# A change to a kernel

A Trainium2 kernel in raw Bass. Each change is traced through the code before it is run; then its result is given, and at the end why.

## The kernel

This version passes the check below. Parts that the changes do not touch are left out, as marked.

~~~python
from contextlib import ExitStack
import concourse.bass as bass
from concourse import mybir
F32 = mybir.dt.float32
F16 = mybir.dt.float16
BF16 = mybir.dt.bfloat16
I32 = mybir.dt.int32
ALU = mybir.AluOpType
ACT = mybir.ActivationFunctionType
AX_X = mybir.AxisListType.X
AX_XY = mybir.AxisListType.XY
ENGINE = mybir.EngineType
P = 128
WIN = 20
FRONT = 12
SHIFT = 5
BACK = WIN - SHIFT
GROUP = 8
# ... lines 19 to 25 stand in the diff
CHUNK = 512
LN_EPS = 1e-5
BN_EPS = 1e-5
def gnn_resnorm_kernel(nc, x, src, dst, edge_attr, etype, norm, weight, w_comp, bias0,
                       eps, w1, b1, gamma, beta, w2, b2, out):
    N, F = x.shape
    E = src.shape[0]
    B = weight.shape[0]
    R = w_comp.shape[0]
    H = w1.shape[1]
    assert F == P and H == 2 * P and R == 32
    T = -(-E // P)
    U = T // UNIT
    GU = GROUP // UNIT
    COUPLES = U // 2
    FRESH = E - (T - 1) * P
    TQ = T // 4
    assert T == 4 * TQ and T % (GROUP * RING) == 0 and 0 < FRESH <= P
    GROUPS = T // GROUP
# ... lines 45 to 47 left out
    assert WIDES * WIDE <= NP and 4 * WIDE <= 512
    CHUNKS = N // CHUNK
    REST = N - CHUNKS * CHUNK
    CT = CHUNK // P
    assert CHUNKS % 2 == 0 and 0 < REST <= P
# ... lines 53 to 56 left out
    assert TQ == 8 * STEPS and 0 < MOST < TQ - 1 and EVEN < N and 32 * B <= 512
    HIGHS = -(-N // P)
    KEYS = HIGHS * WIN
    FAR = 4096.0
    PAIRS = GROUPS // PAIR
    BLOCKS = PAIRS // BLOCK
    PITCH = HIGHS * BACK + 1
    assert SHIFT <= FRONT <= BACK and PITCH % 2 == 0
    assert PAIR * GROUP * P <= 2048 and KEYS <= 512 and FAR > KEYS and BLOCKS % 2 == 1
    PU = PAIR * GU
    RU = RING * GU
    assert T == U * UNIT and 4 % UNIT == 0
    assert GROUPS == PAIR * PAIRS and PAIRS == BLOCK * BLOCKS and RING == PAIR * BLOCK and BLOCK * SPREAD <= 512
    assert U % 2 == 0 and GU == 4 and 2 * (B + 1) * WIN <= 512
    LOOPED = CHUNKS - 1
    FULLS = CHUNKS * CT
    SIDES = 6
    def done_unit(k):
        return -(-(k + 1) * CHUNK * E // (N * UNIT * P)) + 2
# ... lines 76 to 92 stand in the diff
    RUN_AT = {run[0]: n for n, run in enumerate(RUNS)}
    REACHED.append(LOOPED)
    LAST_RUNS = [(b, REACHED[b] * CT, HIGHS) for b in range(BLOCKS)]
    def run_bank(n):
# ... lines 97 to 109 stand in the diff
    with ExitStack() as ctx:
        def sb(name, shape, dt=F32):
            return ctx.enter_context(nc.sbuf_tensor(name, shape, dt))
        def sem(name):
            return ctx.enter_context(nc.semaphore(name))
        attrs = sb("attrs", [P, 2 * GROUP, F])
        weighted_flat = sb("weighted", [P, 2 * GROUP * B * WIN])
        WIDTHS, STARTS, KEY_WIDTHS = (WIN, BACK), (0, SHIFT), (FRONT, BACK)
        HALF = GROUP // 2
        def weighted_tiles(s, i):
            lo = s * HALF * B * sum(WIDTHS) + i * HALF * B * WIDTHS[0]
            return weighted_flat[:, lo:lo + HALF * B * WIDTHS[i]].rearrange("p (t b n) -> p t b n", b=B, n=WIDTHS[i])
        rows_a = attrs[0:TQ, :, :].rearrange("p (i q) f -> p i q f", q=4)
        rows_b = weighted_flat[0:TQ, :].rearrange("p (i q f) -> p i q f", q=4, f=F)
# ... lines 124 to 131 left out
        src_i = sb("src_i", [P, T], I32)
        rel_t = sb("rel_t", [P, T])
        norm_t = sb("norm_t", [P, T])
        key_t = sb("key_t", [P, T])
        base_row = sb("base_row", [1, GROUPS, 2, GU], I32)
# ... lines 137 to 139 left out
        coef = sb("coef", [P, T, B])
        coef_flat = coef[:, :, :].rearrange("p t b -> p (t b)")
        adj_flat = sb("adj_flat", [P, 2 * HIGHS * SPREAD], F16)
        assert 2 * HIGHS * SPREAD >= 20 * P + 2 * T + 32 * TQ
        adj_ring = adj_flat[:, 0:2 * HIGHS * SPREAD].rearrange("p (s n) -> p s n", s=2)
        assert B * WIDE <= B * F
        dst_t = adj_flat[:, 20 * P:20 * P + 2 * T].bitcast(F32)
        quad_hot = adj_flat[:, 0:16 * P].bitcast(BF16).rearrange("p (s e) -> p s e", s=4)
        quad_rows = adj_flat[0:TQ, 20 * P + 2 * T:20 * P + 2 * T + 32 * TQ]
        etype16_rows = adj_flat[0:TQ, 16 * P:20 * P].rearrange("p (q e) -> p q e", q=4)
        etype_rows = coef_flat[0:TQ, 0:4 * P].bitcast(I32).rearrange("p (q e) -> p q e", q=4)
        high_row, unit_row, step_row = (coef_flat[0:1, (8 + 2 * i) * P:(8 + 2 * i) * P + U] for i in range(3))
        assert U <= 2 * P
        etype_hot_flat = sb("etype_hot", [P, 26 * P])
        assert 26 * P >= N and 52 * P >= KEYRING * UNIT * PITCH
# ... lines 155 to 159 left out
        ident16 = sb("ident16", [P, P], F16)
        iota_key = sb("iota_key", [P, PITCH], F16)
        iota_win = sb("iota_win", [P, WIN])
        iota_wide = sb("iota_wide", [P, WIDE])
        wide_starts = sb("wide_starts", [P, WIDES])
        iota_col = sb("iota_col", [P, 1])
# ... lines 166 to 174 stand in the diff
        beta_col = sb("beta_col", [P, 2])
        b2_col = sb("b2_col", [P, 1])
        eps_col = sb("eps_col", [P, 1])
        one_eps = sb("one_eps", [P, 1])
        sums_flat = sb("sums_flat", [P, (B + 1) * NP + SPREAD])
        sums = sums_flat[:, 0:(B + 1) * NP].rearrange("p (b n) -> p b n", n=NP)
        key_hot = etype_hot_flat[:, 0:KEYRING * UNIT * PITCH // 2].bitcast(F16).rearrange("p (s t n) -> p s t n", t=UNIT, n=PITCH)
# ... lines 182 to 195 stand in the diff
            lo = s * HALF * sum(WIDTHS) + i * HALF * WIDTHS[0]
            return hot_flat[:, lo:lo + HALF * WIDTHS[i]].rearrange("p (t n) -> p t n", n=WIDTHS[i])
        wide_hot_sb = weighted_flat[:, B * F + 2 * H:B * F + 2 * H + WIDE]
        wide_weighted = weighted_flat[:, 0:B * WIDE] \
            .rearrange("p (b n) -> p b n", n=WIDE)
        node_stage = attrs[:, 0:2 * CT, :].rearrange("p (s t) f -> p s t f", s=2)
        layer_stage = attrs[:, 2 * CT:4 * CT, :].rearrange("p (s t) f -> p s (t f)", s=2)
        out_stage = gathered_flat[:, 0:HIGHS * F].rearrange("p (t f) -> p t f", f=F)
# ... lines 204 to 209 stand in the diff
                return sums[:, 2, CHUNK // 2 + c * F // 2:CHUNK // 2 + (c + 1) * F // 2].bitcast(BF16)
            return sums[:, 1 + c // 2, k * CHUNK + c % 2 * (CHUNK // 2):k * CHUNK + (c % 2 + 1) * (CHUNK // 2)].bitcast(BF16)
        def sums_rows(r, first, tiles):
            return sums[:, 3 + 2 * r:5 + 2 * r, first:first + tiles * SPREAD // 2].bitcast(F16)
        def flat_rows(flat, first, tiles):
            return flat[:, first:first + BLOCK * tiles * SPREAD // 2].bitcast(F16).rearrange("p (g n) -> p g n", g=BLOCK)
        RUN_WIDTH, LAST_WIDTH = 2 * CT * SPREAD // 2, (HIGHS - (LOOPED - 1) * CT) * SPREAD // 2
# ... lines 217 to 234 stand in the diff
        relu_stage = sums[:, 2:4, 0:2 * CHUNK].rearrange("p s (j n) -> p s j n", j=2)
        bn_part = sb("bn_part", [P, 2, CHUNKS + 1, 6])
        bn_mv = sb("bn_mv", [P, 2, 2])
# ... lines 238 to 242 left out
        ln_part = sb("ln_part", [P, 2, CT, 6])
        ln_mv = sb("ln_mv", [P, 2, CT, 2])
        ln_std = sb("ln_std", [P, 2, CT])
        ln_rstd = sb("ln_rstd", [P, 2, CT])
        ln_shift = sb("ln_shift", [P, 2, CT])
        psum = ctx.enter_context(nc.psum_tensor("psum", [P, 8, 512], F32))
# ... lines 249 to 256 left out
        def pair_counts(p):
            return adj_ring[:, p % 2, :].rearrange("p (h n) -> p h n", n=SPREAD)
# ... lines 259 to 264 left out
        weights_in = sem("weights_in")
# ... lines 266 to 287 left out
        gather_in = [sem(f"gather_in{i}") for i in range(RU)]
        attrs_in = [sem(f"attrs_in{i}") for i in range(2)]
        hot_ready = sem("hot_ready")
        select_ready = sem("select_ready")
        counts_mm = sem("counts_mm")
        sums_mm = sem("sums_mm")
        added = sem("added")
# ... lines 295 to 300 left out
        parts_ready = sem("parts_ready")
        side_ready = sem("side_ready")
        bases_mm = sem("bases_mm")
# ... lines 304 to 309 left out
        st_var = sem("st_var")
        st_std = sem("st_std")
        st_rstd = sem("st_rstd")
# ... lines 313 to 319 stand in the diff
        nbr_added = sem("nbr_added")
        round_done = [sem(f"round_done{r}") for r in range(2)]
        wide_slot = [sem(f"wide_slot{r}") for r in range(2)]
# ... lines 323 to 365 left out
        def chunk_pipeline(engine, *stages, order=None):
            def step(k, s):
                for lag in order or range(len(stages)):
                    stage = stages[lag]
                    if stage is None or isinstance(k, int) and not 0 <= k - lag <= CHUNKS:
                        continue
                    rest = isinstance(k, int) and k - lag == CHUNKS
# ... lines 373 to 375 left out
            for k in range(whole):
                step(k, k % 2)
            with engine.Fori(whole // 2, CHUNKS // 2) as i:
                for s in range(2):
                    step(i * 2 + s, s)
            for k in range(CHUNKS, CHUNKS + len(stages)):
                step(k, k % 2)
        def chunk_bank(k):
            return 5 if k == CHUNKS else 6
# ... lines 385 to 388 left out
        attr_tiles = edge_attr[0:(T - 1) * P, :].rearrange("(t p) f -> p t f", p=P)
        last_edges = slice(E - P, E)
        @block.sync
        def _(sp):
            for s in range(2):
                sp.sem_inc(x1_out[s], 16)
            def load_rows(rows, ap, signal, spare=None):
# ... lines 396 to 398 left out
                sp.dma_start(rows[TQ - 1:TQ, 0:3, :],
                             ap[(T - 4) * P:(T - 1) * P].rearrange("(t q e) -> t q e", q=3, e=P)).then_inc(signal, 16)
# ... lines 401 to 419 left out
            with sp.If(wide < 1):
                def load_attrs(g):
                    if g >= 2:
                        sp.wait_ge(sums_mm, (g - 1) * GU // 2)
                    lo = g % 2 * GROUP
                    own = GROUP - 1 if g + 1 == GROUPS else GROUP
                    sp.dma_start(attrs[:, lo:lo + own, :],
                                 attr_tiles[:, g * GROUP:g * GROUP + own, :]).then_inc(attrs_in[g % 2], 16)
                    if own < GROUP:
                        sp.dma_start(attrs[:, lo + own, :], edge_attr[last_edges, :]).then_inc(attrs_in[g % 2], 16)
                def store_adjacency(p):
                    sp.wait_ge(counts_added, (p + 1) * (PU - 1))
# ... lines 432 to 438 stand in the diff
                    else:
                        sp.dma_start(target[0:REST, :], rows_of(x, k, REST)).then_inc(rest_back, 16)
                def counts_of(b, first, last):
                    return adjacency[:, b * BLOCK:(b + 1) * BLOCK, first * SPREAD:last * SPREAD]
                def stored(b):
# ... lines 444 to 457 stand in the diff
                    if n >= LASTS:
                        sp.wait_ge(nbr_mm, NRUNS + 1 + n - LASTS + 1)
                    sp.dma_start(last_buffer(n), counts_of(b, first, last)).then_inc(last_in[n % LASTS], 16)
                load_attrs(0)
                load_attrs(1)
# ... lines 463 to 488 stand in the diff
                def load_attr(t, rows):
                    wait_alone(sp, wide_tile[0], t + 1)
                    sp.dma_start(attrs[:, 0, :], rows).then_inc(wide_attr, 16)
                with sp.Fori(0, T - 1) as t:
                    load_attr(t, edge_attr[bass.ds(t * P, P), :])
                load_attr(T - 1, edge_attr[last_edges, :])
# ... lines 495 to 500 left out
                def store_x1(i, k, s, n):
                    wait_alone(sp, x1_ready, (k + 2) * CT + len(tiles_of(n)))
# ... lines 503 to 505 left out
                with sp.Fori(0, CHUNKS // 2 - 1) as i:
# ... lines 507 to 509 left out
                load_x(CHUNKS, 0, REST)
                for s in range(2):
                    store_x1(CHUNKS // 2 - 1, CHUNKS - 2 + s, s, CHUNK)
                store_x1(CHUNKS // 2, CHUNKS, 0, REST)
                sp.wait_ge(x1_out[0], 16 * (CHUNKS // 2 + 2))
                sp.wait_ge(x1_out[1], 16 * (CHUNKS // 2 + 1))
            def store_out(k, s, n):
                wait_alone(sp, out_ready, (k + 2) * CT + len(tiles_of(n)))
                sp.dma_start(rows_of(out, k, n), out_stage[:, bass.ds(k * CT, CT), :] if n == CHUNK
                             else out_stage[0:n, k * CT, :]).then_inc(out_done, 16)
            chunk_pipeline(sp, store_out)
            sp.wait_ge(out_done, 16 * (CHUNKS + 1))
        @block.gpsimd
        def _(pool):
# ... lines 524 to 538 left out
            nc.gpsimd.iota(iota_key[:, :], [[1, PITCH]], base=0, channel_multiplier=0, **IMPRECISE).then_inc(const_ready, 1)
            nc.gpsimd.memset(zero_col[:, :], 0.0).then_inc(const_ready, 1)
            nc.gpsimd.memset(ln_eps_col[:, :], LN_EPS).then_inc(const_ready, 1)
            def gather_unit(u):
                if u >= RU:
                    pool.wait_ge(sums_mm, (u - RU) // 2 + 1)
                for t in range(u * UNIT, (u + 1) * UNIT):
                    pool.indirect_dma_start(
                        gathered[:, t % (RING * GROUP), :], None, x[:, :],
                        bass.IndirectOffsetOnAxis(src_i[:, t:t + 1], 0)).then_inc(gather_in[u % RU], 16)
            pool.wait_ge(src_i_ready, 1)
            for u in range(RU):
                gather_unit(u)
            wide = read_flag(pool, ENGINE.Pool)
            with pool.If(wide < 1):
                for u in range(RU, U):
                    gather_unit(u)
            with pool.Else():
                for s in range(RU):
                    pool.wait_ge(gather_in[s], 16 * UNIT)
                for r, table in enumerate((x, x1_table)):
                    if r == 1:
                        pool.wait_ge(x1_out[0], 16 * (CHUNKS // 2 + 2))
                        pool.wait_ge(x1_out[1], 16 * (CHUNKS // 2 + 1))
                    with pool.Fori(0, T) as t:
# ... lines 564 to 568 left out
        def _(act):
            act.sem_inc(agg_relu, 2)
            act.sem_inc(out_ready, 2 * CT)
# ... lines 572 to 577 left out
            nc.scalar.activation(sums_flat[:, :], zero_col[:, 0:1].to_broadcast([P, (B + 1) * NP + SPREAD]),
                                 ACT.Copy).then_inc(zeroed, 1)
            act.dma_start(bias0_col[:, :], bias0.rearrange("(p a) -> p a", a=1)).then_inc(weights_in, 16)
            act.dma_start(b2_col[:, :], b2.rearrange("(p a) -> p a", a=1)).then_inc(weights_in, 16)
            for col, vec in ((b1_col, b1), (gamma_col, gamma), (beta_col, beta)):
                for j in range(2):
                    act.dma_start(col[:, j:j + 1],
# ... lines 585 to 594 stand in the diff
                                             zero_col[:, 0:1].to_broadcast([P, size]), ACT.Copy)
                if j == GROUP - 1:
                    piece.then_inc(adj_zeroed, 1)
            def copy_counts(u):
                p, j = u // PU, u % PU
                if u % GU == 0:
                    offsets = nc.values_load_multi_w_load_instructions(
                        base_row[0:1, u // GU, 1, :], engines=(ENGINE.Activation,), min_val=0, max_val=SPREAD - WIN,
                        skip_runtime_bounds_check_because="the flag says so")[1]
                    places[:] = offsets
# ... lines 605 to 607 left out
                else:
                    act.wait_ge(counts_copied, u)
                    if u > SIDES:
                        act.wait_ge(counts_added, (u - SIDES) - (u - SIDES) // PU)
                act.wait_ge(counts_mm, u + 1)
                if j == 0:
                    nc.scalar.activation(target[:, :, 0:WIN], counts, ACT.Copy).then_inc(counts_copied, 1)
                else:
                    nc.scalar.activation(side[:, u % SIDES, :].unsqueeze(2), counts[:, :, 0:1],
                                         ACT.Copy).then_inc(side_ready, 1)
                    nc.scalar.activation(target[:, :, bass.ds(places[u % GU] + 1, WIN - 1)], counts[:, :, 1:WIN],
                                         ACT.Copy).then_inc(counts_copied, 1)
            def keep_agg(k, n):
                act.wait_ge(bases_mm, k + 1)
                nc.scalar.activation(chunk_row(0, k)[:, 0:n], psum[:, chunk_bank(k), 0:n], ACT.Relu,
                                     bias=bias0_col[:, 0:1]).then_inc(agg_kept, 1)
            def chunk_deviations(k, n):
                c, rows = len(tiles_of(n)), min(n, P)
                act.wait_ge(st_var, k * CT + c)
                nc.scalar.activation(ln_std[0:rows, k % 2, 0:c], ln_mv[0:rows, k % 2, 0:c, 1], ACT.Sqrt,
                                     bias=ln_eps_col[0:rows, 0:1]).then_inc(st_std, 1)
            def keep_x1_columns(k, n):
                act.wait_ge(x1_back, k + 1)
                nc.scalar.activation(x1_t[:, k * CHUNK:k * CHUNK + n], psum[:, chunk_bank(k), 0:n],
                                     ACT.Copy).then_inc(x1_kept, 1)
            places = [None] * GU
            with act.If(wide < 1):
                act.wait_ge(coef_ready, STEPS)
                for j in range(GROUP):
                    zero_adjacency(0, j)
                for u in range(U):
# ... lines 639 to 645 left out
                    for k in range(LOOPED):
                        if u == FIRST[k] + 4:
                            keep_agg(k, CHUNK)
                        if u == FIRST[k] + 9:
# ... lines 650 to 658 stand in the diff
                for k, n in late_chunks:
                    chunk_deviations(k, n)
                for k, n in late_chunks:
                    keep_x1_columns(k, n)
            def wide_slots(r):
                for s in range(RU):
                    act.wait_ge(gather_in[s], 16 * UNIT)
                with act.Fori(0, T) as t:
# ... lines 667 to 673 left out
            def deviations(r):
                def stage(k, s, n):
                    c, rows = len(tiles_of(n)), min(n, P)
                    act.wait_ge(ln_var[r], k * CT + c)
                    nc.scalar.activation(ln_std[0:rows, s, 0:c], ln_mv[0:rows, s, 0:c, 1], ACT.Sqrt,
                                         bias=ln_eps_col[0:rows, 0:1]).then_inc(ln_std_ready[r], 1)
                return stage
            def keep_x1(k, s, n):
                act.wait_ge(x1_turned, k + 3)
                nc.scalar.activation(x1_t[:, span(k, n)], psum[:, 4 + s, 0:n], ACT.Copy).then_inc(x1_t_ready, 1)
# ... lines 684 to 690 stand in the diff
            act.wait_ge(weights_in, 16 * 12)
            def keep_hidden(k, s, n):
                act.wait_ge(hidden_mm, k + 1)
# ... lines 694 to 705 left out
            def normalise_out(k, s, n):
                act.wait_ge(shift_ready, k + 1)
                for i, rows in tiles_of(n):
                    nc.scalar.activation(out_stage[0:rows, bass.ds(k * CT + i, 1), :].rearrange("p t f -> p (t f)"),
# ... lines 710 to 714 left out
        def _(pe):
# ... lines 716 to 719 left out
            def turn(rows, bank):
                turned_rows = psum[:, bank, 0:T].rearrange("p (t q) -> p q t", q=4)
# ... lines 722 to 738 left out
            for place, col in ((0, base_col), (U, high_col)):
                unit_rows = psum[0:1, 4, place:place + U].rearrange("p (t h) -> p h t", h=2)
# ... lines 741 to 749 left out
            nc.tensor.matmul(psum[0:1, 4, 2 * U:2 * U + 8], ones_col[:, :], beyond[:, :],
                             start=True, stop=True).then_inc(turned, 1)
            def coefficient_products(k):
# ... lines 753 to 759 left out
                tiles = psum[:, 7 - c % 2 * 7, k % 2 * 16 * B:(k % 2 + 1) * 16 * B].rearrange("p (j q b) -> p q j b", q=4, b=B)
# ... lines 761 to 773 left out
            def narrow_sums():
                pe.wait_ge(coef_ready, STEPS)
                def sums_of_unit(u):
                    g, s, w = u // GU, u // GU % 2, u // 2
                    pe.wait_ge(gather_in[u % RU], (u // RU + 1) * 16 * UNIT)
                    if u % GU == 0:
                        pe.wait_ge(attrs_in[s], (g // 2 + (2 if g + 1 == GROUPS else 1)) * 16)
                        pe.wait_ge(select_ready, g + 1)
                    if u % 2 == 0 and w >= 3:
                        pe.wait_ge(added, 2 * (w - 2))
                    ps = unit_psum(u)
                    for i in range(UNIT):
                        nc.tensor.matmul(ps[:, 0:B, STARTS[i]:STARTS[i] + WIDTHS[i]],
                                         gathered[:, (u * UNIT + i) % (RING * GROUP), 0:F],
                                         weighted_tiles(s, i)[:, u % GU, :, :],
                                         start=(i == 0), stop=(i == UNIT - 1))
                    for i in range(UNIT):
                        j = (u * UNIT + i) % GROUP
                        last = nc.tensor.matmul(ps[:, B, STARTS[i]:STARTS[i] + WIDTHS[i]], attrs[:, s * GROUP + j, :],
                                                hot_tiles(s, i)[:, u % GU, :],
                                                start=(i == 0), stop=(i == UNIT - 1))
                    if u % 2:
                        last.then_inc(sums_mm, 1)
                def counts_of_unit(u):
# ... lines 798 to 800 left out
                    for i in range(UNIT):
                        source = key_hot[:, u % KEYRING, i, 0:HIGHS * KEY_WIDTHS[i]].rearrange("p (h n) -> p h n", h=HIGHS)
                        for lo, hi in ((0, FRONT), (FRONT, WIN)):
                            if STARTS[i] < hi and lo < STARTS[i] + KEY_WIDTHS[i]:
                                lo = max(lo, STARTS[i])
                                last = nc.tensor.matmul(adj_counts(u)[:, :, lo:hi], low_hot[:, u % KEYRING, i, :],
                                                        source[:, :, lo - STARTS[i]:hi - STARTS[i]],
                                                        start=(i == 0), stop=(i == UNIT - 1 and hi == WIN))
                    last.then_inc(counts_mm, 1)
                def bases(k, n, first, last):
                    bank = psum[:, chunk_bank(k), 0:n]
                    for b in range(first, last):
                        product = nc.tensor.matmul(bank, w_base[:, b, :], sums[:, b, k * CHUNK:k * CHUNK + n],
                                                   start=(b == 0), stop=(b == B - 1))
                    if last == B:
                        product.then_inc(bases_mm, 1)
# ... lines 817 to 822 left out
                def turn_norm(k, n):
                    pe.wait_ge(st_norm, k * CT + len(tiles_of(n)))
# ... lines 825 to 827 left out
                    last.then_inc(x1_back, 1)
                def block_products(bank, buffer, first, last):
                    counts = buffer.rearrange("p g (h n) -> p g h n", n=SPREAD)
                    for h in range(first, last):
                        k, i = h // CT, h % CT
                        rows = REST if k == CHUNKS else P
                        for c in range(3):
                            product = nc.tensor.matmul(psum[:, bank, 0:BLOCK * SPREAD],
                                                       x1_part(k, c)[0:rows, i * F:(i + 1) * F],
                                                       counts[0:rows, :, h - first, :], start=(h == first and c == 0),
# ... lines 838 to 853 stand in the diff
                    for k in range(LOOPED):
                        step = u - FIRST[k]
                        if step == 0:
                            pe.wait_ge(added, done_unit(k))
                            own_bank = [m for m in range(runs_before(u // 2)) if run_bank(m) == 6]
                            if own_bank:
                                pe.wait_ge(nbr_added, BLOCK * (own_bank[-1] + 1))
                        if 0 <= step < 4:
                            bases(k, CHUNK, 2 * step, 2 * step + 2)
                        if step == 5:
                            turn_back(k, CHUNK)
                        if step == 13:
                            turn_norm(k, CHUNK)
# ... lines 867 to 878 stand in the diff
                turn_norm(CHUNKS, REST)
                pe.wait_ge(parts_ready, CHUNKS + 1)
                for n, (b, first, last) in enumerate(LAST_RUNS):
                    pe.wait_ge(last_in[n % LASTS], 16 * (n // LASTS + 1))
                    if n >= 4:
                        pe.wait_ge(nbr_added, BLOCK * (NRUNS + 1 + n - 3))
                    block_products(n % 4, last_buffer(n), first, last)
            def wide_round(r):
                with pe.Fori(0, T) as t:
# ... lines 888 to 890 left out
                    with pe.Fori(0, WIDES) as w:
                        if r == 0:
                            pe.wait_ge(wide_select, t * WIDES + w + 1)
                            for h in range(B // 4):
                                nc.tensor.matmul(psum[:, h, 0:4 * WIDE], gathered[:, 0, 0:F],
# ... lines 896 to 898 left out
                        else:
                            pe.wait_ge(wide_hot[r], t * WIDES + w + 1)
                            last = nc.tensor.matmul(wide_psum(B), gathered[:, 0, 0:F], wide_hot_sb[:, :],
# ... lines 902 to 908 left out
            def through_bases(k, s, n):
                pe.wait_ge(agg_relu, k + 1)
                for b in range(B):
                    last = nc.tensor.matmul(psum[:, s, 0:n], w_base[:, b, :], sums[:, b, span(k, n)],
# ... lines 913 to 918 left out
            def turn_x1(k, s, n):
                pe.wait_ge(x1_ready, (k + 2) * CT + len(tiles_of(n)))
# ... lines 921 to 927 left out
            with pe.Else():
                wide_round(0)
                pe.wait_ge(round_done[0], 1)
                pe.wait_ge(weights_in, 16 * 12)
                chunk_pipeline(pe, through_bases, turn_agg, turn_x1)
                wide_round(1)
            pe.wait_ge(weights_in, 16 * 12)
# ... lines 935 to 950 left out
            def turn_out(k, s, n):
                pe.wait_ge(out_t_ready, k + 3)
                pe.wait_ge(out_ready, k * CT + CT)
# ... lines 954 to 956 left out
        def _(dve):
            steps = [0]
            def link(instruction):
                steps[0] += 1
                instruction.then_inc(prep, 1)
                dve.wait_ge(prep, steps[0])
# ... lines 963 to 966 left out
            dve.sem_inc(x1_ready, 2 * CT)
# ... lines 968 to 974 left out
            nc.vector.tensor_copy(src_i[:, :], psum[:, 0, 0:T]).then_inc(src_i_ready, 1)
# ... lines 976 to 1031 left out
            def weight_hot(g, s):
# ... lines 1033 to 1038 left out
                last.then_inc(select_ready, 1)
# ... lines 1040 to 1043 left out
            nc.vector.tensor_copy(norm_t[:, :], psum[:, 0, 0:T]).then_inc(norm_ready, 1)
# ... lines 1045 to 1104 left out
            def keys_hot(u):
                if u >= KEYRING:
                    dve.wait_ge(counts_mm, u - KEYRING + 1)
# ... lines 1108 to 1115 left out
            def chunk_residual(k, n):
# ... lines 1117 to 1128 left out
                dve.wait_ge(st_stats, k * CT + c)
# ... lines 1130 to 1141 left out
            def chunk_split(k, n, half):
# ... lines 1143 to 1145 left out
                if half == 0:
                    dve.wait_ge(st_norm, k * CT + c)
# ... lines 1148 to 1150 left out
                else:
# ... lines 1152 to 1154 left out
                    nc.vector.tensor_tensor(part[2], rest, part[1], ALU.subtract).then_inc(parts_ready, 1)
            def chunk_own(k, n):
                dve.wait_ge(x1_kept, k + 1)
# ... lines 1158 to 1160 left out
            def block_bases(b):
                return nc.values_load_multi_w_load_instructions(
                    base_row[0:1, :, 0, :].rearrange("p (g h) j -> p g h j", h=PAIR)[:, b * BLOCK:(b + 1) * BLOCK, 0, 0],
                    engines=(ENGINE.DVE,), min_val=0,
                    max_val=N - 1, skip_runtime_bounds_check_because="bases are node numbers")[1]
            def add_block(n, bank, firsts):
                dve.wait_ge(nbr_mm, n + 1)
                for j in range(BLOCK):
                    window = sums_flat[:, bass.ds(firsts[j] + B * NP, SPREAD)]
                    if BLOCK * n + j:
                        dve.wait_ge(nbr_added, BLOCK * n + j)
                    nc.vector.tensor_tensor(window, psum[:, bank, j * SPREAD:(j + 1) * SPREAD], window,
                                            ALU.add).then_inc(nbr_added, 1)
            def narrow_sums():
                for u in range(KEYRING - 1):
                    keys_hot(u)
                def shared_column(u, share):
# ... lines 1178 to 1183 left out
                    nc.vector.tensor_tensor(shared, side[:, u % SIDES, :].unsqueeze(2), shared, ALU.add).then_inc(counts_added, 1)
                waiting = []
                for w in range(COUPLES):
                    g = 2 * w // GU
                    if w % 2 == 0:
                        places = nc.values_load_multi_w_load_instructions(
                            base_row[0:1, g, :, :].rearrange("p h j -> p (h j)"), engines=(ENGINE.DVE,), min_val=0,
# ... lines 1191 to 1196 stand in the diff
                    for k in range(LOOPED):
                        if w == FIRST[k] // 2 + 9:
                            dve.wait_ge(own_added, k + 1)
                    for j in range(2):
                        u = 2 * w + j
                        window = sums[:, :, bass.ds(places[u % GU], WIN)]
# ... lines 1203 to 1216 stand in the diff
                    waiting = [(2 * w + j, shares[(2 * w + j) % GU]) for j in range(2)]
                    for k in range(LOOPED):
                        if w == FIRST[k] // 2 + 3:
                            chunk_residual(k, CHUNK)
                        if w == FIRST[k] // 2 + 5:
                            chunk_norm(k, CHUNK)
                            chunk_split(k, CHUNK, 0)
                        if w == FIRST[k] // 2 + 6:
                            chunk_split(k, CHUNK, 1)
                        if w == FIRST[k] // 2 + 8:
                            dve.wait_ge(added, 2 * w + 2)
                            dve.wait_ge(nbr_added, BLOCK * runs_before(w))
                            chunk_own(k, CHUNK)
                    if w % 2 == 1 and g + 2 < GROUPS:
# ... lines 1231 to 1235 left out
                dve.wait_ge(added, U)
                if COUPLES - 1 in RUN_AT:
                    add_block(RUN_AT[COUPLES - 1], run_bank(RUN_AT[COUPLES - 1]), block_bases(RUNS[-1][1]))
                late_chunks = ((CHUNKS - 1, CHUNK), (CHUNKS, REST))
# ... lines 1240 to 1245 left out
                add_block(NRUNS, 7, block_bases(BLOCKS - 1))
                dve.wait_ge(nbr_added, BLOCK * (NRUNS + 1))
                for k, n in late_chunks:
                    chunk_own(k, n)
                dve.wait_ge(own_added, CHUNKS + 1)
                for n, (b, first, last) in enumerate(LAST_RUNS):
                    add_block(NRUNS + 1 + n, n % 4, block_bases(b))
                dve.wait_ge(nbr_added, BLOCK * (NRUNS + 1 + BLOCKS))
            def wide_round(r):
                adds = 2 if r == 0 else 1
                with dve.Fori(0, T) as t:
# ... lines 1257 to 1276 left out
                dve.wait_ge(wide_add[r], T * WIDES * adds + 1)
                dve.sem_inc(round_done[r], 1)
            def statistics(r, k, s, n, source):
                for i, rows in tiles_of(n):
                    nc.vector.bn_stats(ln_part[0:rows, s, i, :], source(i, rows)).then_inc(ln_stats[r], 1)
                wait_alone(dve, ln_stats[r], k * CT + len(tiles_of(n)))
# ... lines 1283 to 1292 left out
            def first_residual(k, s, n):
# ... lines 1294 to 1298 left out
                nc.vector.tensor_tensor(node_stage[0:rows, s, 0:c, :],
                                        psum[0:rows, 2 + s, 0:c * P].rearrange("p (t f) -> p t f", f=F),
# ... lines 1301 to 1305 left out
                normalise(0, k, s, n, tile, tile, x1_ready)
            def add_own(k, s, n):
                dve.wait_ge(x1_t_ready, k + 3)
# ... lines 1309 to 1315 stand in the diff
                dve.sem_inc(round_done[1], 1)
            with dve.Else():
                wide_round(0)
                chunk_pipeline(dve, first_residual, first_norm, order=(1, 0))
                chunk_pipeline(dve, add_own)
                dve.wait_ge(own_added, CHUNKS + 1)
# ... lines 1322 to 1328 left out
            dve.wait_ge(bn_step, 2 * (CHUNKS + 1))
# ... lines 1330 to 1346 left out
            def second_shift(k, s, n):
                c, top = len(tiles_of(n)), min(n, P)
                dve.wait_ge(ln_std_ready[1], k + 1)
                dve.wait_ge(out_ready, k * CT + CT)
# ... lines 1351 to 1358 left out
def kernel(**inputs):
# ... lines 1360 to 1365 left out
    for name in _INS:
# ... lines 1367 to 1370 left out
        args.append(nc.dram_tensor(f"in_{name}_dram", a.shape, _mybir.dt.from_np(a.dtype), kind="ExternalInput").ap())
    args.append(nc.dram_tensor("out_0_dram", inputs['x'].shape, _mybir.dt.float32, kind="ExternalOutput").ap())
# ... lines 1373 to 1375 left out
~~~

## The check

Each version is built for the chip and then run in the instruction-level simulator with its race detector on. The run must end, and the outputs must be finite and agree with the reference within bounds. A version can fail by a data race, a semaphore race, a deadlock, NaN or inf, wrong values, a read of memory that it has not written, or a refusal by the build. The simulator fills memory that was never written with NaN and refuses most reads of bytes that still belong to an earlier tile.

## Change 1, to the kernel above

~~~diff
--- before.py
+++ after.py
@@ -19,7 +19,7 @@
 UNIT = 2
 RING = 4
 PAIR = 2
-KEYRING = 4
+KEYRING = 6
 SLOTS = 4
 SPREAD = 144
 BLOCK = 2
@@ -76,17 +76,38 @@
     FIRST = [-(-(done_unit(k) + 4) // 2) * 2 for k in range(LOOPED)]
     STRIDE = done_unit(1) - done_unit(0)
     assert FIRST[-1] + 20 < U and all(done_unit(k) == done_unit(0) + k * STRIDE for k in range(LOOPED))
+    NEARS, FARS, COEFS = 2, 2, 5
+    RUN_TILES = CT * SPREAD
+    FREE_COEF = -(-RUN_TILES // (GROUP * B))
+    LEAD = 3
+    def split_step(k):
+        return (FIRST[k] // 2 + 8) // 2
+    def block_step(b):
+        return BLOCK * PAIR * b + (5 if b < BLOCKS - 2 else 4)
+    def places_for(chunks):
+        places = [(i, split_step(chunks - 1)) for i in range(NEARS)]
+        places += [(NEARS + i, split_step(2)) for i in range(FARS)]
+        if chunks == 1:
+            places = [(NEARS + FARS + i, (i + 1) * FREE_COEF - 2) for i in range(COEFS)] + places
+        return places
     def plan_runs():
-        runs, reached = [], [0] * (BLOCKS - 1)
+        runs, reached, used = [], [0] * (BLOCKS - 1), {}
         for w in range(COUPLES):
             held = any(first - 2 <= 2 * w + 1 <= first + 15 for first in FIRST)
             ready = sum(2 * w >= first + 16 for first in FIRST)
-            best = max((min(2, ready - reached[b]) if w >= 8 * b + 12 else 0, -b) for b in range(BLOCKS - 1))
-            if best[0] <= 0 or held and w % 2:
+            best = max((min(2, ready - reached[b]) if w >= 2 * block_step(b) + (5 if b < BLOCKS - 2 else 6) else 0, -b) for b in range(BLOCKS - 1))
+            if held and w % 2:
                 continue
-            b = -best[1]
-            runs.append((w, b, reached[b], reached[b] + best[0]))
-            reached[b] += best[0]
+            for chunks in range(best[0], 0, -1):
+                b = -best[1]
+                steps = [(max(opens, -(-used.get(place, 0) // 2), block_step(b)), i, place)
+                         for i, (place, opens) in enumerate(places_for(chunks))]
+                step, _, place = min(steps)
+                if 2 * step + 2 + LEAD <= w:
+                    runs.append((w, b, reached[b], reached[b] + chunks, place, step))
+                    reached[b] += chunks
+                    used[place] = w
+                    break
         return runs, reached
     RUNS, REACHED = plan_runs()
     NRUNS = len(RUNS)
@@ -97,13 +118,8 @@
         return 6 + (RUNS[n][0] + 1) % 2
     def runs_before(w):
         return sum(run[0] < w for run in RUNS)
-    def run_ring(n):
-        return 4 if 2 * RUNS[n][0] >= FIRST[2] + 16 else 2
-    RUN_BUF = []
-    for n in range(NRUNS):
-        RUN_BUF.append((RUN_BUF[-1] + 1) % run_ring(n) if n else 0)
     def run_uses(n):
-        return [m for m in range(n) if RUN_BUF[m] == RUN_BUF[n]]
+        return [m for m in range(n) if RUNS[m][4] == RUNS[n][4]]
     assert HIGHS * SPREAD % GROUP == 0
     adjacency = nc.dram_tensor("adjacency", (P, PAIRS, HIGHS * SPREAD), F16, kind="Internal").ap()
     x1_table = nc.dram_tensor("x1_table", (N, F), F32, kind="Internal").ap()
@@ -166,9 +182,6 @@
         own_col = sb("own_col", [P, 1])
         zero_col = sb("zero_col", [P, 1])
         ln_eps_col = sb("ln_eps_col", [P, 1])
-        assert 2 * H <= (T - RING * GROUP) * B
-        w1_sb = coef_flat[:, 0:H]
-        w2_sb = coef_flat[:, H:2 * H].rearrange("p (j o) -> p j o", j=2)
         bias0_col = sb("bias0_col", [P, 1])
         b1_col = sb("b1_col", [P, 2])
         gamma_col = sb("gamma_col", [P, 2])
@@ -182,14 +195,20 @@
         x1_t = sums[:, B - 1, 0:N]
         gathered_flat = sb("gathered_flat", [P, RING * GROUP * (F + P // 2)])
         gathered = gathered_flat[:, 0:RING * GROUP * F].rearrange("p (t f) -> p t f", f=F)
-        low_hot = gathered_flat[:, RING * GROUP * F:RING * GROUP * F + KEYRING * UNIT * P // 2].bitcast(F16) \
+        LOW_AT = KEYRING * UNIT * PITCH // 2
+        assert LOW_AT + KEYRING * UNIT * P // 2 <= 26 * P
+        low_hot = etype_hot_flat[:, LOW_AT:LOW_AT + KEYRING * UNIT * P // 2].bitcast(F16) \
             .rearrange("p (s t n) -> p s t n", t=UNIT, n=P)
-        LOW = RING * GROUP * F + KEYRING * UNIT * P // 2
+        LOW = RING * GROUP * F
+        W_AT = LOW + T
+        SIDE_AT = W_AT + B * F
+        OUT_AT = SIDE_AT + SIDES * HIGHS // 2 + 1
+        assert OUT_AT + 2 * H <= RING * GROUP * (F + P // 2)
         low_t = gathered_flat[:, LOW:LOW + T]
-        w_base = gathered_flat[:, LOW + T:LOW + T + B * F].rearrange("p (b o) -> p b o", b=B)
-        side = gathered_flat[:, LOW + T + B * F:LOW + T + B * F + SIDES * HIGHS // 2].bitcast(F16) \
-            .rearrange("p (s h) -> p s h", h=HIGHS)
-        assert LOW + T + B * F + SIDES * HIGHS // 2 <= RING * GROUP * (F + P // 2)
+        w_base = gathered_flat[:, W_AT:W_AT + B * F].rearrange("p (b o) -> p b o", b=B)
+        side = gathered_flat[:, SIDE_AT:SIDE_AT + SIDES * HIGHS // 2].bitcast(F16).rearrange("p (s h) -> p s h", h=HIGHS)
+        w1_sb = gathered_flat[:, OUT_AT:OUT_AT + H]
+        w2_sb = gathered_flat[:, OUT_AT + H:OUT_AT + 2 * H].rearrange("p (j o) -> p j o", j=2)
         src_slots = sb("src_slots", [P, RING * GROUP], I32)
         hot_flat = sb("hot", [P, 2 * GROUP * WIN])
         def hot_tiles(s, i):
@@ -204,6 +223,8 @@
         x_stage = gathered_flat[:, HIGHS * F:HIGHS * F + 2 * CHUNK].rearrange("p (s t f) -> p s t f", s=2, f=F)
         attrs_flat = attrs[:, :, :].rearrange("p t f -> p (t f)")
         def chunk_row(r, k):
+            if k == CHUNKS - 1 and r == 1:
+                return attrs_flat[:, CHUNK:2 * CHUNK]
             return sums[:, 3 + r, k * CHUNK:(k + 1) * CHUNK] if k < CHUNKS else attrs_flat[:, r * P:(r + 1) * P]
         def x1_part(k, c):
             if k == CHUNKS:
@@ -217,18 +238,23 @@
         assert RUN_WIDTH <= 2 * CHUNK and 2 * RUN_WIDTH <= 3 * CHUNK
         assert all(HIGHS - first <= HIGHS - (LOOPED - 1) * CT for _, first, _ in LAST_RUNS)
         assert 2 * RUN_WIDTH + 2 * LAST_WIDTH <= LOOPED * CHUNK
+        assert 4 * LAST_WIDTH <= T * B and COEFS * RUN_TILES <= T * B
         assert 6 * LAST_WIDTH <= RING * GROUP * F and 2 * LAST_WIDTH <= 2 * GROUP * B * WIN
         assert BLOCK * LOOPED * CT * SPREAD // 2 <= 26 * P
         def run_buffer(n):
-            place = RUN_BUF[n]
-            return sums_rows(place % 2, place // 2 * RUN_WIDTH, (RUNS[n][3] - RUNS[n][2]) * CT)
-        LASTS = 8
+            place, tiles = RUNS[n][4], (RUNS[n][3] - RUNS[n][2]) * CT
+            if place >= NEARS + FARS:
+                return flat_rows(coef_flat, (place - NEARS - FARS) * RUN_TILES, tiles)
+            return sums_rows(place % 2, place // 2 * RUN_WIDTH, tiles)
+        LASTS = 10
         def last_buffer(n):
             tiles, place = LAST_RUNS[n][2] - LAST_RUNS[n][1], n % LASTS
             if place < 4:
                 return sums_rows(place % 2, 2 * RUN_WIDTH + place // 2 * LAST_WIDTH, tiles)
-            if place < 7:
-                return flat_rows(gathered_flat, (place - 4) * 2 * LAST_WIDTH, tiles)
+            if place < 6:
+                return flat_rows(coef_flat, (place - 4) * 2 * LAST_WIDTH, tiles)
+            if place < 9:
+                return flat_rows(gathered_flat, (place - 6) * 2 * LAST_WIDTH, tiles)
             return flat_rows(weighted_flat, 0, tiles)
         row_buffer = flat_rows(etype_hot_flat, 0, LOOPED * CT)
         hidden = sums[:, 0:2, 0:N]
@@ -313,7 +339,7 @@
         st_norm = sem("st_norm")
         x1_back = sem("x1_back")
         x1_kept = sem("x1_kept")
-        run_in = [sem(f"run_in{i}") for i in range(4)]
+        run_in = [sem(f"run_in{i}") for i in range(NEARS + FARS + COEFS)]
         last_in = [sem(f"last_in{i}") for i in range(LASTS)]
         row_in = sem("row_in")
         nbr_mm = sem("nbr_mm")
@@ -432,7 +458,10 @@
                     sp.dma_start(adjacency[:, p:p + 1, :].rearrange("p g n -> p (g n)"),
                                  adj_ring[:, p % 2, :]).then_inc(adj_out[p % 2], 16)
                 def load_rows_of_x(k):
-                    sp.wait_ge(bases_mm, k + 1)
+                    if k < LOOPED:
+                        sp.wait_ge(bases_mm, k + 1)
+                    else:
+                        sp.wait_ge(sums_mm, COUPLES - GU // 2)
                     target = chunk_row(1, k)
                     if k < CHUNKS:
                         sp.dma_start(target.rearrange("p (t f) -> p t f", f=F), rows_of(x, k, CHUNK)).then_inc(rows_back, 16)
@@ -444,14 +473,17 @@
                     for i in range(2):
                         sp.wait_ge(adj_out[i], 16 * (b + 1))
                 def load_run(n):
-                    w, b, first, last = RUNS[n]
+                    w, b, first, last, place, step = RUNS[n]
                     stored(b)
-                    chunks = 3 if run_ring(n) == 4 else last
-                    sp.wait_ge(x1_back, chunks)
-                    sp.wait_ge(parts_ready, chunks)
+                    if place >= NEARS + FARS:
+                        sp.wait_ge(select_ready, (place - NEARS - FARS + 1) * FREE_COEF)
+                    else:
+                        chunks = 3 if place >= NEARS else last - first
+                        sp.wait_ge(x1_back, chunks)
+                        sp.wait_ge(parts_ready, chunks)
                     if run_uses(n):
                         sp.wait_ge(nbr_mm, run_uses(n)[-1] + 1)
-                    sp.dma_start(run_buffer(n), counts_of(b, first * CT, last * CT)).then_inc(run_in[RUN_BUF[n]], 16)
+                    sp.dma_start(run_buffer(n), counts_of(b, first * CT, last * CT)).then_inc(run_in[place], 16)
                 def load_last(n):
                     b, first, last = LAST_RUNS[n]
                     stored(b)
@@ -463,26 +495,27 @@
                 for g in range(GROUPS):
                     if g + 2 < GROUPS:
                         load_attrs(g + 2)
-                    if g % PAIR == PAIR - 1:
-                        store_adjacency(g // PAIR)
+                    for n in range(NRUNS):
+                        if RUNS[n][5] == g:
+                            load_run(n)
                     for k in range(LOOPED):
                         if g == (FIRST[k] + 3) // GU:
                             load_rows_of_x(k)
-                    for w in (2 * g + 3, 2 * g + 4):
-                        if w in RUN_AT:
-                            load_run(RUN_AT[w])
+                    if g % PAIR == PAIR - 1:
+                        store_adjacency(g // PAIR)
                 sp.wait_ge(x1_back, LOOPED)
                 sp.wait_ge(parts_ready, LOOPED)
+                load_rows_of_x(CHUNKS - 1)
+                load_rows_of_x(CHUNKS)
                 for n in range(4):
                     load_last(n)
+                sp.wait_ge(counts_mm, U)
+                stored(BLOCKS - 1)
+                sp.dma_start(row_buffer, counts_of(BLOCKS - 1, 0, LOOPED * CT)).then_inc(row_in, 16)
                 sp.wait_ge(sums_mm, COUPLES)
+                sp.wait_ge(nbr_mm, NRUNS)
                 for n in range(4, LASTS):
                     load_last(n)
-                load_rows_of_x(CHUNKS - 1)
-                load_rows_of_x(CHUNKS)
-                stored(BLOCKS - 1)
-                sp.wait_ge(counts_mm, U)
-                sp.dma_start(row_buffer, counts_of(BLOCKS - 1, 0, LOOPED * CT)).then_inc(row_in, 16)
                 for n in range(LASTS, BLOCKS):
                     load_last(n)
             with sp.Else():
@@ -585,10 +618,9 @@
                                   vec[j * P:(j + 1) * P].rearrange("(p a) -> p a", a=1)).then_inc(weights_in, 16)
             act.dma_start(eps_col[:, :], eps.partition_broadcast(P)).then_inc(weights_in, 16)
             act.dma_start(w_base, weight.rearrange("b i o -> i b o")).then_inc(weights_in, 16)
+            act.dma_start(w1_sb, w1[:, :]).then_inc(weights_in, 16)
+            act.dma_start(w2_sb, w2.rearrange("(j p) o -> p j o", p=P)).then_inc(weights_in, 16)
             wide = read_flag(act, ENGINE.Activation)
-            def load_weights():
-                act.dma_start(w1_sb, w1[:, :]).then_inc(weights_in, 16)
-                act.dma_start(w2_sb, w2.rearrange("(j p) o -> p j o", p=P)).then_inc(weights_in, 16)
             def zero_adjacency(s, j):
                 size = HIGHS * SPREAD // GROUP
                 piece = nc.scalar.activation(adj_ring[:, s, j * size:(j + 1) * size],
@@ -650,9 +682,6 @@
                             chunk_deviations(k, CHUNK)
                         if u == FIRST[k] + 14:
                             keep_x1_columns(k, CHUNK)
-                    if u == U - RU:
-                        act.wait_ge(select_ready, GROUPS - RING)
-                        load_weights()
                 late_chunks = ((CHUNKS - 1, CHUNK), (CHUNKS, REST))
                 for k, n in late_chunks:
                     keep_agg(k, n)
@@ -684,7 +713,6 @@
             with act.If(wide > 0):
                 wide_slots(0)
                 act.wait_ge(round_done[0], 1)
-                load_weights()
                 act.wait_ge(weights_in, 16 * 12)
                 chunk_pipeline(act, relu_agg, deviations(0), keep_x1)
                 wide_slots(1)
@@ -838,16 +866,16 @@
                                                        stop=(h == last - 1 and c == 2))
                     product.then_inc(nbr_mm, 1)
                 def run_products(n):
-                    w, b, first, last = RUNS[n]
-                    pe.wait_ge(run_in[RUN_BUF[n]], 16 * (len(run_uses(n)) + 1))
+                    w, b, first, last, place, step = RUNS[n]
+                    pe.wait_ge(run_in[place], 16 * (len(run_uses(n)) + 1))
                     pe.wait_ge(parts_ready, last)
                     before = [m for m in range(n) if run_bank(m) == run_bank(n)]
                     if before:
                         pe.wait_ge(nbr_added, BLOCK * (before[-1] + 1))
                     if run_bank(n) == 6:
-                        pe.wait_ge(x1_kept, last)
+                        pe.wait_ge(x1_kept, sum(start <= 2 * w for start in FIRST))
                     block_products(run_bank(n), run_buffer(n), first * CT, last * CT)
-                pe.wait_ge(weights_in, 16 * 10)
+                pe.wait_ge(weights_in, 16 * 12)
                 for u in range(U):
                     sums_of_unit(u)
                     counts_of_unit(u)
@@ -867,12 +895,15 @@
                     if u % 2 and u // 2 in RUN_AT:
                         run_products(RUN_AT[u // 2])
                 pe.wait_ge(added, U)
-                pe.wait_ge(nbr_added, BLOCK * NRUNS)
+                own_bank = [m for m in range(NRUNS) if run_bank(m) == 6]
+                if own_bank:
+                    pe.wait_ge(nbr_added, BLOCK * (own_bank[-1] + 1))
                 bases(CHUNKS - 1, CHUNK, 0, B)
                 pe.wait_ge(counts_copied, U)
                 bases(CHUNKS, REST, 0, B)
                 turn_back(CHUNKS - 1, CHUNK)
                 turn_back(CHUNKS, REST)
+                pe.wait_ge(nbr_added, BLOCK * NRUNS)
                 pe.wait_ge(row_in, 16)
                 block_products(7, row_buffer, 0, LOOPED * CT)
                 turn_norm(CHUNKS - 1, CHUNK)
@@ -1191,6 +1222,8 @@
                             max_val=N - 1, skip_runtime_bounds_check_because="bases are node numbers")[1]
                         shares = [nc.s_assert_within(place, 0, SPREAD - WIN, skip_runtime_bounds_check_because=
                                                      "the flag says so") for place in places[GU:2 * GU]]
+                    if w - 1 in RUN_AT:
+                        firsts = block_bases(RUNS[RUN_AT[w - 1]][1])
                     dve.wait_ge(sums_mm, w + 1)
                     if runs_before(w - 1) > runs_before(w - 2):
                         dve.wait_ge(nbr_added, BLOCK * runs_before(w - 1))
@@ -1203,14 +1236,13 @@
                         if u:
                             dve.wait_ge(added, u)
                         nc.vector.tensor_tensor(window, unit_psum(u), window, ALU.add).then_inc(added, 1)
-                    if w - 1 in RUN_AT:
-                        n = RUN_AT[w - 1]
-                        firsts = block_bases(RUNS[n][1])
-                        dve.wait_ge(added, 2 * w + 2)
-                        add_block(n, run_bank(n), firsts)
                     for u in (2 * w + KEYRING - 1, 2 * w + KEYRING):
                         if u < U:
                             keys_hot(u)
+                    if w - 1 in RUN_AT:
+                        n = RUN_AT[w - 1]
+                        dve.wait_ge(added, 2 * w + 2)
+                        add_block(n, run_bank(n), firsts)
                     for u, share in waiting:
                         if u % PU:
                             shared_column(u, share)
@@ -1309,7 +1341,7 @@
                 total = sums[:, B, span(k, n)]
                 nc.vector.scalar_tensor_tensor(total, x1_t[:, span(k, n)], one_eps[:, 0:1], total,
                                                ALU.mult, ALU.add).then_inc(own_added, 1)
-            dve.wait_ge(weights_in, 16 * 10)
+            dve.wait_ge(weights_in, 16 * 12)
             link(nc.vector.tensor_scalar(one_eps[:, :], eps_col[:, :], 1.0, None, ALU.add))
             with dve.If(wide < 1):
                 narrow_sums()
~~~

### Trace

1. The diff, in order.
   - KEYRING goes 4→6.
   - `plan_runs` now gives each run a place and a load step. Places 0-1 and 2-3 are in sums; places 4-8 are in coef.
   - `run_uses` goes by place. w1/w2 leave coef for gathered_flat. low_hot moves to etype_hot_flat, and low_t, w_base and side shift.
   - `chunk_row(1, CHUNKS-1)` moves to attrs. LASTS goes 8→10, with two buffers in coef. run_in has 9 semaphores.
   - SP gets new waits and a new order. The w1/w2 DMAs are issued early, and weights_in waits become 16*12.
   - The bank 6 wait on x1_kept changes. PE's tail waits change. On DVE, `block_bases` moves up and `add_block` moves below `keys_hot`.

2. Sizes. Planes up to 6 and `x1_t` in plane B-1, with `2*(B+1)*WIN <= 512`, fit B=8. `COEFS*RUN_TILES` = 5*576 = 2880 <= 8T needs T >= 360. The adj_flat assert with HIGHS=25 gives 7200 >= 2560+10T, so T <= 464. With BLOCKS odd, T=416: U=208, COUPLES=104, GROUPS=52, BLOCKS=13, CHUNKS=6, LOOPED=5. FIRST is then about 40, 74, 108, 142, 176 (stride 34). N and E are not printed, so these are inferred.

3. Layout. LOW_AT = 6*2*376/2 = 2256, plus 768 = 3024 <= 3328. In gathered_flat (6144): low_t 4096, w_base 4512, side 5536 (75 used), w1 at 5612, w2 ending at 6124. All fit without overlap. Total SBUF does not grow.

4. Could low_hot in etype_hot_flat overwrite one-hots still being read? `keys_hot` starts in DVE's `narrow_sums`, where key_hot already overwrites the same tensor after coefficient work. The exact coefficient lines are left out. Ring reuse: at w, `keys_hot` makes 2w+5 and 2w+6 and waits counts_mm 2w and 2w+1. The prologue makes 0..4, w=0 makes 5 and 6 (6 waits counts_mm 1), and w=100 makes 205 and 206. No unit is missed. `sums_mm` w+1 comes from unit 2w+1, after the counts of 2w, so no cycle forms.

5. x_stage spans 3200..4224 and now overlaps low_t[0:128]. It serves the wide branch. Whether `wide_round` reads low_t is left out, and the visible narrow path does not use x_stage.

6. Does the plan keep every REACHED at 4 or more, as the assert asks? By hand, w=28 takes b0 in coef0 at step 7 (19<=28). w=33 takes b1 in coef0 at step 14, and w=34 takes b2 in near0 at step 14. In the middle, w=63 gives b6 two chunks in near0 at step 29 (63<=63), and w=79 and 80 give b8 four. w=88 and 90 give b9 four; 92 and 94 bring b6 and b7 to four. w=96 and 97 give b10 four. w=102 (near0, step 48) and w=103 (near1, step max(48,49)=49, 103<=103) give b11 four. The assert holds, and the last step 49 is < 52.

7. Coef places. Place 4 covers coef 0:576, tiles 0..71, groups 0..8, and its load waits `select_ready` 9. Place 5 is groups 9..17 and waits 18. Place 8 waits 45. The last DVE instruction of each `weight_hot` increments, so the reads are over. w1/w2 no longer live there.

8. Near and far places. Near with one chunk is 288 columns, inside chunk 0, with x1_back 1. With two it is 576 columns, with x1_back 2. Far is 576..1152, with x1_back 3. Each also waits parts_ready, and reuse waits nbr_mm of the previous use. On one place the next DMA follows the product that consumed the previous one, so run_in counts stay unambiguous.

9. Deadlock on SP? A load at step s waits for a run at couple <= 2s; attrs through group s+2 are issued. Earlier runs were loaded at steps <= (w-5)/2 < s. At step 14, the load waits nbr_mm of w=28 or x1_back 1 (u=53, w=26). `load_rows_of_x(0)` went out at g=10, DVE needs it at w=23, and same-g reuse waits only for w<=20. `stored(b)` needs the store at g=4b+3, and steps are >= 4b+4. Moving `store_adjacency` last in g delays only pair g//2; PE at couple 2s needs the ring slot stored at about g<=s-3. No cycle.

10. Chunk 5 rows go to attrs_flat 512:1024 and the rest rows to 128:256, both attrs slot 0. The load waits `sums_mm` 102, so groups 0..50 are done. Group 51 uses slot 1, flat 1024:2048. Chunk 6 rows occupy 0:512, so nothing overlaps. Loading before bases(5) no longer touches plane 4.

11. Last loads. Places 0-3 are at sums columns 1152..2448 < 2560, after x1_back 5 and parts_ready 5. The row buffer (2880 floats) waits `counts_mm` U, which covers key_hot and low_hot. Coef, gathered (3*1296=3888 <= 4096) and weighted places wait sums_mm 104 and nbr_mm NRUNS. n=10 reuses place 0 after nbr_mm NRUNS+2, which is product n=0. The counts agree.

12. PSUM. Bank 6 is taken by odd w outside held spans. `sum(start <= 2*w ...)` is the number of chunks whose phase is over; ACT keeps columns at FIRST+14 while such a run is at FIRST+16 or later, so it is reachable. In the tail, w=103 uses bank 6 and w=102 bank 7. bases(5) waits for the last bank 6 add, and block_products(7) waits nbr_added for all runs. The PSUM page of the Trainium skill makes two engines on one bank and quadrant at once an error; these waits separate them.

13. DVE. `add_block` still waits added 2w+2. The next couple but one waits nbr_added of `runs_before(w-1)`, and `chunk_own` waits `runs_before(w)`, whose run w-1 is issued earlier in that same iteration. `firsts` is loaded in the same iteration that uses it.

14. weights_in: bias0, b2, six columns, eps, w_base, w1, w2 = 12 DMAs, all issued before the branch. PE and DVE wait for the full 192, as the DMA page of the Trainium skill requires. No visible wait remains at 160.

15. Weighing. The riskiest new access is the adjacency DMA over coef, closed by `select_ready` (place-3)*9 on the way in and by nbr_mm NRUNS before the last buffers. The low_t/x_stage overlap stays open only in unseen wide code. The forecast is a pass.

Verdict before the run: it passes the check (chance of passing: 80 in 100).

### Result

The version passed the check. It also gave the right result on a Trainium2 chip.

## Why change 1 passed

A near version failed with a data race:

~~~text
PsumBankConflict: PSUM bank conflict (core 0): PE WRITE(psum) and the earlier Activation READ(psum) both use PSUM bank 6, partitions 0-31, and nothing orders them: the earlier instruction is Activation instruction #482 and engine PE is only synchronized with Activation instructions through #479.
Prior Instruction I-4363 : ACT Activation wait:S[x1_back]>=4 out=[dt.float32@sums_flat_set+23544:[[28440, 128], [1, 512]]] in=[dt.float32@psum_set+3072:[[4096, 128], [1, 512]], 0, 1, 0] func=ActivationFunctionType.Copy  update:S[x1_kept]++1
[cut]
~~~

From that version to this one:

~~~diff
--- before.py
+++ after.py
@@ -874,5 +874,5 @@
                         pe.wait_ge(nbr_added, BLOCK * (before[-1] + 1))
                     if run_bank(n) == 6:
-                        pe.wait_ge(x1_kept, last)
+                        pe.wait_ge(x1_kept, sum(start <= 2 * w for start in FIRST))
                     block_products(run_bank(n), run_buffer(n), first * CT, last * CT)
                 pe.wait_ge(weights_in, 16 * 12)
~~~

The easiest break is PSUM bank 6. `turn_norm` fills it for a looped chunk, ACT's `keep_x1_columns` reads it at `u == FIRST[k] + 14`, and a run at an odd couple rewrites it from `FIRST[k] + 16` on. The new planner lets that run consist of old chunks. With FIRST inferred as 40, 74, 108, 142, 176, couple 79 takes block 8, chunks 0 and 1, so `last` is 2, while chunk 3's columns are still being read (u=156, against the run at u=159). `pe.wait_ge(x1_kept, last)` then asks for 2 where 4 is needed.

The near version's message shows this kind of pair: a PE write against the ACT copy with `x1_back>=4`, reading offset 3072, which is bank 6. That couple 79 is the writer is likely; the message does not name the PE instruction. `sum(start <= 2 * w for start in FIRST)` gives 4 there, one for each phase begun, and odd couples inside a phase are excluded by `held`.

In the earlier kernel a hand run of the old plan has the first odd run after each phase take the newest chunk, so `last` equalled that count. The rule is in the code and the message; the PSUM skill page also makes two engines on one bank and quadrant at once an error.

The trace in hindsight. The forecast was right. Step 12 decided it: it cites the new `x1_kept` count and bank 6, but checks only that the count is reachable, never that a run's `last` can lie below it. Step 15 names another access as riskiest.

Step 6 is false in "w=103 (near1, step max(48,49)=49": on its own FIRST values, far1 was last used at couple 85, so its step is max(31, 43, 48) = 48 and it wins. Its "the last step 49" is therefore 48. The assert still holds.

FIRST in step 2 is inferred. Step 4 leans on left-out coefficient lines. The x_stage/low_t overlap of step 5 lies in left-out wide code, and the result does not show whether that branch ran.

To carry over. When a planner may reorder which chunks a product uses, check that each wait guarding a shared PSUM bank counts the bank's latest earlier reader, not the newest chunk the product consumes.
